# A change to a kernel

A Trainium2 kernel in raw Bass. Each change is traced through the code before it is run; then its result is given, and at the end why.

## The inputs

From the reference program:

~~~python
kernel_name = 'mk_gps_d2_gnn_r8_052da7'
~~~

The reference program's inputs, by name, type and shape:

~~~text
x: float32 [6250, 256]
src: int32 [200000]
dst: int32 [200000]
edge_type_8: int32 [200000]
L0_gnn_Wp: float32 [256, 256]
L0_gnn_a_src: float32 [1, 8, 32]
L0_gnn_a_trg: float32 [1, 8, 32]
L0_gnn_Wskip: float32 [256, 256]
L0_gnn_bias: float32 [256]
L0_mix_Wq: float32 [256, 256]
L0_mix_Wk: float32 [256, 256]
L0_mix_Wv: float32 [256, 256]
L0_mix_Wm: float32 [256, 256]
L0_mix_W1: float32 [512, 512]
L0_mix_W2: float32 [512, 256]
L0_mix_g1: float32 [256]
L0_mix_b1: float32 [256]
L0_mix_g2: float32 [256]
L0_mix_b2: float32 [256]
L0_ffn_W_fx: float32 [256, 512]
L0_ffn_b_fx: float32 [512]
L0_ffn_W_x: float32 [256, 512]
L0_ffn_b_x: float32 [512]
L0_ffn_W_slice: float32 [64, 64]
L0_ffn_b_slice: float32 [64]
L0_ffn_W_q: float32 [64, 64]
L0_ffn_W_k: float32 [64, 64]
L0_ffn_W_v: float32 [64, 64]
L0_ffn_W_out: float32 [512, 256]
L0_ffn_b_out: float32 [256]
L0_ffn_temperature: float32 [1, 8, 1, 1]
L1_gnn_weight: float32 [8, 256, 256]
L1_gnn_bias: float32 [256]
L1_mix_Wqkv: float32 [768, 256]
L1_mix_bqkv: float32 [768]
L1_mix_Wproj: float32 [256, 256]
L1_mix_bproj: float32 [256]
L1_mix_temperature: float32 [1, 8, 1, 1]
L1_ffn_gate_w: float32 [256, 8]
L1_ffn_gate_b: float32 [8]
L1_ffn_W1: float32 [8, 256, 512]
L1_ffn_b1: float32 [8, 512]
L1_ffn_W2: float32 [8, 512, 256]
L1_ffn_b2: float32 [8, 256]
~~~

## The kernel

This version passes the check below. Parts that the changes do not touch are left out, as marked.

~~~python
import struct
from contextlib import ExitStack
import concourse.bass as bass
from concourse import mybir
ALU = mybir.AluOpType
ACT = mybir.ActivationFunctionType
AX = mybir.AxisListType
F32 = mybir.dt.float32
BF16 = mybir.dt.bfloat16
I32 = mybir.dt.int32
I16 = mybir.dt.int16
RMAX = bass.bass_isa.ReduceOp.max
N, C, E = 6250, 256, 200000
P = 125
NT = N // P
# ... lines 16 to 19 left out
G = 13
# ... lines 21 to 23 left out
TW = C + H
# ... lines 25 to 39 left out
        body(n - n % w + u, u)
def in_units_last(eng, body):
    for n in range(2):
        body(n, n, False)
    with eng.Fori(1, NT // 2 - 1) as i:
        for u in range(2):
            body(i * 2 + u, u, False)
    for n in range(NT - 2, NT):
        body(n, n % 2, n == NT - 1)
def first(unit):
    return isinstance(unit, int) and unit == 0
def later(unit, w=2):
    return not (isinstance(unit, int) and unit < w)
def constants(nc, m):
    sb = m.sb
    m.ident = sb("ident", [128, 128], F32)
    m.ones = sb("ones", [128, 128], F32)
    m.count_p = sb("count_p", [128, P], F32)
    m.ones3 = sb("ones3", [3, 128], BF16)
    m.s_const = m.sem("s_const")
    with m.block() as block:
        @block.gpsimd
        def _(pool):
            pool.memset(m.ident[:, :], 0.0).then_inc(m.s_const, 1)
            pool.memset(m.ones[:, :], 1.0).then_inc(m.s_const, 1)
            pool.memset(m.ones3[:, :], 1.0)
            pool.iota(m.count_p[:, :], [[1, P]], base=0, channel_multiplier=0,
                      allow_small_or_imprecise_dtypes=True)
            pool.wait_ge(m.s_const, 2)
            pool.affine_select(out=m.ident[:, :], in_=m.ident[:, :], compare_op=ALU.not_equal, fill=1.0,
                               base=0, pattern=[[-1, 128]], channel_multiplier=1)
def three_terms(dve, m, row, rest, term, out):
    dve.tensor_copy(term, row)
    dve.drain()
    dve.tensor_scalar(out, term, m.ident[0:3, 0:1], None, ALU.mult)
    dve.tensor_tensor(rest, row, term, ALU.subtract)
    dve.drain()
    for k in (1, 2):
        dve.tensor_copy(term, rest)
        dve.drain()
        dve.scalar_tensor_tensor(out=out, in0=term, scalar=m.ident[0:3, k:k + 1], in1=out, op0=ALU.mult, op1=ALU.add)
        if k == 1:
            dve.tensor_tensor(rest, rest, term, ALU.subtract)
        dve.drain()
def row_sums(dve, m, n):
    dve.bn_stats(m.tmp[:, 6 * n:6 * n + 6], m.x[:, n, :])
def row_statistics(nc, m, mean, rstd, tmp, name):
    six = tmp[:, 0:NT * 6].rearrange("p (t s) -> p t s", s=6)
    d = tmp[:, NT * 6:NT * 7]
    v = tmp[:, NT * 7:NT * 8]
    s_var, s_std = m.sem(f"s_var_{name}"), m.sem(f"s_std_{name}")
    with m.block() as block:
        @block.vector
        def _(dve):
            dve.tensor_tensor(mean[:, :], six[:, :, 1], six[:, :, 4], ALU.add)
            dve.tensor_tensor(d, six[:, :, 1], six[:, :, 4], ALU.subtract)
            dve.tensor_tensor(v, six[:, :, 2], six[:, :, 5], ALU.add)
            dve.drain()
            dve.tensor_scalar(mean[:, :], mean[:, :], 0.5, None, ALU.mult)
            dve.scalar_tensor_tensor(out=d, in0=d, scalar=0.25, in1=d, op0=ALU.mult, op1=ALU.mult)
            dve.tensor_scalar(v, v, 1.0 / C, LN_EPS, ALU.mult, ALU.add)
            dve.drain()
            dve.tensor_tensor(v, v, d, ALU.add).then_inc(s_var, 1)
            dve.wait_ge(s_std, 1)
            dve.reciprocal(rstd[:, :], v)
        @block.scalar
        def _(act):
            act.wait_ge(s_var, 1)
            act.activation(v, v, ACT.Sqrt).then_inc(s_std, 1)
def weave(plan, **streams):
    for name in plan:
        next(streams[name], None)
FS = 2048
KEY_BIT = 0x20000000
NOWHERE = 63 * 128 + 127
LOCAL = range(1, 12)
ACROSS = range(12, 19)
TURNS = 2 * len(ACROSS) + 1
MASKS = 2
PAIRS = NT // 2
# ... lines 120 to 125 stand in the diff
    m.spare_no = hold("spare_no", [128, NT, 2], I32)
    m.spare_node = hold("spare_node", [128, NT, 2], I32)
    p_i = hold("p_i", [128, 1], I32)
    bit = hold("bit", [128, 8], I32)
    sign = hold("sign", [128, 8], F32)
    s_iota = m.sem("s_sort_iota")
    with m.block() as block:
        @block.gpsimd
        def _(pool):
            pool.iota(p_i[:, :], [[0, 1]], base=0, channel_multiplier=1).then_inc(s_iota, 1)
            pool.iota(m.spare_no[:, :, :], [[0, NT], [128, 2]], base=0, channel_multiplier=1).then_inc(s_iota, 1)
            pool.iota(m.spare_node[:, :, :], [[128, NT], [0, 2]], base=NOBODY, channel_multiplier=0).then_inc(s_iota, 1)
        @block.vector
        def _(dve):
            dve.memset(bit[:, 7:8], 0)
            dve.wait_ge(s_iota, 3)
            for k in range(7):
                dve.tensor_scalar(bit[:, k:k + 1], p_i[:, :], k, 1, ALU.logical_shift_right, ALU.bitwise_and)
            dve.drain()
            dve.tensor_scalar(sign[:, :], bit[:, :], -2.0, 1.0, ALU.mult, ALU.add)
            dve.drain()
            dve.tensor_copy(m.flip[:, 0:1], sign[:, 0:1])
            dve.tensor_scalar(m.flip[:, 1:2], sign[:, 0:1], -1.0, None, ALU.mult)
            dve.tensor_tensor(m.flip[:, 2:9], sign[:, 0:7], sign[:, 1:8], ALU.mult)
def pair_at(slot, step):
# ... lines 151 to 158 stand in the diff
        bits = lambda x: x.bitcast(I32)
        Q = FS // 4
        keys = [sb(f"keys{u}", [128, FS], F32) for u in range(3)]
        upper = sb("upper", [128, FS // 2], F32)
        bank = [ps(f"bank{k}", [128, 512]) for k in range(4)]
        p_n, p_c = bank[0], bank[1]
        s_load, s_prep, s_mask, s_count, s_wide, s_need, s_cols, s_turned, s_upper, s_kept = (
            sem("se_" + x) for x in ("s_load", "s_prep", "s_mask", "s_count", "s_wide", "s_need", "s_cols", "s_turned",
                                     "s_upper", "s_kept"))
        s_fill, s_node_t, s_src = sem("se_s_fill"), sem("se_s_node_t"), sem("se_s_src")
        xnt = sb("xnt", [128, 2, N], F32)
        w_q, w_m = sb("mq_w_q", [128, 2, C], F32), sb("mq_w_m", [128, 2, C], F32)
        rstd1 = sb("rstd1", [P, NT], F32)
        eps = sb("eps", [P, 1], F32)
        p_t, p_a, p_b, p_kv = (ps(f"rowbank{k}", [128, 512]) for k in range(4))
        s_x, s_wp, s_wq, s_w1, s_zero, s_wsc, s_pad, s_eps = (sem("ro_" + x) for x in (
            "s_x", "s_wp", "s_wq", "s_w1", "s_zero", "s_wsc", "s_pad", "s_eps"))
        s_var0, s_std0, s_norm0 = (sem("ro_" + x) for x in ("s_var0", "s_std0", "s_norm0"))
        s_xn, s_tr, s_xt, s_mb, s_ma, s_kmin, s_kexp, s_sc, s_kv, s_mkv, s_act, s_blocks = (sem("pr_" + x) for x in (
            "s_xn", "s_tr", "s_xt", "s_mb", "s_ma", "s_kmin", "s_kexp", "s_sc", "s_kv", "s_mkv", "s_act", "s_blocks"))
        s_out = [sem(f"pr_s_out{u}") for u in range(2)]
        s_q, s_min, s_exp, s_qf, s_num, s_mn, s_tm, s_mt, s_o, s_var, s_std, s_norm, s_xm, s_tz, s_zt, s_h, s_relu, s_y = (
            sem("mi_" + x) for x in ("s_q", "s_min", "s_exp", "s_qf", "s_num", "s_mn", "s_tm", "s_mt", "s_o", "s_var",
                                     "s_std", "s_norm", "s_xm", "s_tz", "s_zt", "s_h", "s_relu", "s_y"))
        s_yvar, s_ystd, s_ynorm, s_hn, s_used = (sem("mi_" + x) for x in ("s_yvar", "s_ystd", "s_ynorm", "s_hn", "s_used"))
        w_ps = sb("w_ps", [128, 2, 2 * C], F32)
        w_kv = sb("w_kv", [128, 2, 2 * C], F32)
        w_sc = sb("w_sc", [128, 2, 2 * H], F32)
        a_row = sb("a_row", [128, 2, C], F32)
        skip_b = sb("skip_b", [1, C], F32)
        prep = ExitStack()
        pb = lambda name, shape, dt: prep.enter_context(nc.sbuf_tensor(name, shape, dt))
        key_a, key_b, key_c, tile_i = (pb(x, [P, EC], I32) for x in ("key_a", "key_b", "key_c", "tile_i"))
        tile16 = pb("tile16", [P, EC], BF16)
        mask = [pb(f"mask{u}", [P, EC], BF16) for u in range(2)]
        pick = pb("pick", [P, NT, NT], BF16)
        count = pb("count", [NT, 1], F32)
        wide = pb("wide", [NT, 128], F32)
        need = pb("need", [128, NT], I32)
        live = pb("live", [128, NT, 2], I32)
        spare = pb("spare", [128, NT, 2], I32)
        prep.close()
        early = ExitStack()
        eb = lambda name, shape: early.enter_context(nc.sbuf_tensor(name, shape, F32))
        prod = eb("prod", [128, 2, 2, C])
        xn = [eb(f"xn{u}", [P, C]) for u in range(2)]
        row = [eb(f"row{u}", [P, TW]) for u in range(2)]
        skip = [eb(f"skip{u}", [P, C]) for u in range(2)]
        kmin = [eb(f"kmin{u}", [P, C]) for u in range(2)]
        kf = [eb(f"kf{u}", [P, C]) for u in range(2)]
        vf = [eb(f"vf{u}", [P, 2, 129]) for u in range(2)]
        pad_row = eb("pad_row", [1, TW])
        zero = eb("zero", [128, 258])
        early.close()
        kv = sb("mq_kv", [128, 2, 132], F32)
        qmin = sb("mq_qmin", [128, 2, 2 * P], F32)
        qf = sb("mq_qf", [128, 2, 2 * P], F32)
        z = sb("mq_z", [P, 2, 2, 4], F32)
        mn = sb("mq_mn", [P, 2, C], F32)
        mt = sb("mq_mt", [128, 2, 2, P], F32)
        xm = sb("mm_xm", [P, 2, C], F32)
        zt = sb("mm_zt", [128, 2, 2 * P], F32)
        ht = sb("mm_ht", [128, 4, 2 * P], F32)
        hn = sb("ma_hn", [P, 2, C], F32)
        w1 = sb("mm_w1", [128, 4, 2 * C], F32)
        w2 = sb("mm_w2", [128, 4, C], F32)
        gb = sb("mm_gb", [128, 2, 2], F32)
        gb2 = sb("ma_gb", [P, 2, C], F32)
        six, ysix = sb("mi_six", [P, 2, 6], F32), sb("mi_ysix", [P, 2, 6], F32)
        small, ysmall = sb("mi_small", [P, 6, 2], F32), sb("mi_ysmall", [P, 6, 2], F32)
        plan = early_plan()
        def sums_of(dve, rows_of, six_of, small_of, s_out_var):
            for j in range(2):
                dve.bn_stats(six_of[:, j, :], rows_of[0:P, C * j:C * j + C])
            dve.drain()
            dve.tensor_tensor(small_of[:, 0, :], six_of[:, :, 1], six_of[:, :, 4], ALU.add)
            dve.tensor_tensor(small_of[:, 1, :], six_of[:, :, 1], six_of[:, :, 4], ALU.subtract)
            dve.tensor_tensor(small_of[:, 2, :], six_of[:, :, 2], six_of[:, :, 5], ALU.add)
            dve.drain()
            dve.scalar_tensor_tensor(out=small_of[:, 1, :], in0=small_of[:, 1, :], scalar=0.25, in1=small_of[:, 1, :],
# ... lines 239 to 247 left out
        with m.block() as block:
            @block.sync
            def _(sp):
                def sort_work():
# ... lines 252 to 267 left out
                    for k in range(2 * COUNTED):
# ... lines 269 to 275 left out
                    for k in range(SORTED):
                        yield
                def row_work():
                    sp.wait_ge(s_zero, 3)
                    sp.dma_start(m.table0[N:N + 1, :], pad_row[:, :]).then_inc(s_pad, 16)
                    sp.dma_start(w1[:, :, :], a["L0_mix_W1"].rearrange("(c p) n -> p c n", p=128)).then_inc(s_w1, 16)
                    sp.dma_start(w2[:, :, :], a["L0_mix_W2"].rearrange("(c p) n -> p c n", p=128)).then_inc(s_w1, 16)
                    for c in range(2):
                        sp.dma_start(gb[:, 0, c:c + 1], a["L0_mix_g1"][128 * c:128 * c + 128].rearrange("(p o) -> p o", o=1)).then_inc(s_w1, 16)
                        sp.dma_start(gb[:, 1, c:c + 1], a["L0_mix_b1"][128 * c:128 * c + 128].rearrange("(p o) -> p o", o=1)).then_inc(s_w1, 16)
                    sp.dma_start(gb2[:, 0, :], a["L0_mix_g2"].rearrange("(o c) -> o c", o=1).broadcast_to((P, C))).then_inc(s_w1, 16)
                    sp.dma_start(gb2[:, 1, :], a["L0_mix_b2"].rearrange("(o c) -> o c", o=1).broadcast_to((P, C))).then_inc(s_w1, 16)
# ... lines 288 to 301 left out
                weave(plan, sort=sort_work(), rows=row_work())
# ... lines 303 to 307 left out
            def _(dve):
                def sort_work():
# ... lines 310 to 369 left out
                    for s in range(1):
# ... lines 371 to 373 left out
                        def compare(at, j, lo, hi, turned=None):
                            i = buf[at][:, lo:hi].rearrange("p (k two j) -> p k two j", two=2, j=j)
                            low, high = i[:, :, 0, :], i[:, :, 1, :]
                            if turned is not None:
# ... lines 378 to 475 left out
                def row_work():
# ... lines 477 to 513 left out
                    for n in range(NT + 1):
                        if n >= 1:
                            e = n - 1
                            dve.wait_ge(s_kexp, e + 1)
                            dve.scalar_tensor_tensor(out=kf[e % 2][:, :], in0=p_b[0:P, 0:C], scalar=0.0,
                                                     in1=kf[e % 2][:, :], op0=ALU.max, op1=ALU.add).then_inc(s_kv, 1)
                        yield
                        if n < NT:
                            u = n % 2
                            dve.wait_ge(s_mb, n + 1)
                            dve.tensor_scalar(kmin[u][:, :], p_b[0:P, 0:C], 0.0, None, ALU.min).then_inc(s_kmin, 1)
# ... lines 525 to 532 left out
                    for g in range(2):
                        for h in range(4):
                            r = slice(32 * h, 32 * h + 32)
                            dve.tensor_copy(kv[r, g, 32 * h:32 * h + 32], p_kv[r, 129 * g + 32 * h:129 * g + 32 * h + 32])
                            ins = dve.tensor_copy(kv[r, g, 128 + h:129 + h], p_kv[r, 129 * g + 128:129 * g + 129])
# ... lines 538 to 544 left out
                    for slot in range(-LEAD, SPAN * PAIRS + TAIL):
                        i = pair_at(slot, 13)
                        if i is not None:
                            dve.wait_ge(s_ystd, i + 1)
                            norm_of(dve, ysmall, s_ynorm)
                        i = pair_at(slot, 1)
                        if i is not None:
                            dve.wait_ge(s_num, i + 1)
                            for j, p_m in enumerate((p_a, p_kv)):
# ... lines 554 to 558 left out
                            for j, p_m in enumerate((p_a, p_kv)):
# ... lines 560 to 565 left out
                        i = pair_at(slot, 3)
                        if i is not None:
                            dve.wait_ge(s_o, i + 1)
                            sums_of(dve, p_a, six, small, s_var)
                        i = pair_at(slot, 4)
                        if i is not None:
                            dve.wait_ge(s_std, i + 1)
                            norm_of(dve, small, s_norm)
                        i = pair_at(slot, 12)
                        if i is not None:
                            dve.wait_ge(s_y, i + 1)
                            sums_of(dve, p_b, ysix, ysmall, s_yvar)
                        i = pair_at(slot, 14)
                        if i is not None:
                            if i == 0:
                                dve.wait_ge(s_w1, 128)
                            dve.wait_ge(s_hn, i + 1)
# ... lines 583 to 587 left out
                        i = pair_at(slot, 15)
                        if i is not None:
                            dve.tensor_tensor(m.x[:, 2 * i:2 * i + 2, :], m.x[:, 2 * i:2 * i + 2, :], hn[:, :, :],
                                              ALU.add).then_inc(s_used, 1)
                        i = pair_at(slot, -2)
                        if i is not None:
# ... lines 594 to 596 left out
                        i = pair_at(slot, -1)
                        if i is not None:
# ... lines 599 to 602 left out
                weave(plan, sort=sort_work(), rows=row_work())
            @block.scalar
            def _(act):
                def sort_work():
                    for k in range(2 * COUNTED):
# ... lines 608 to 629 left out
                def row_work():
# ... lines 631 to 640 left out
                    for n in range(NT):
                        u = n % 2
                        act.wait_ge(s_tr, n + 1)
                        act.copy(xnt[:, :, n * P:n * P + P], p_t[:, 0:2 * P].rearrange("p (c n) -> p c n", c=2)).then_inc(s_xt, 1)
# ... lines 645 to 651 left out
                        act.copy(vf[u][:, :, 0:128], p_b[0:P, C:2 * C].rearrange("p (g v) -> p g v", g=2))
# ... lines 653 to 665 left out
                    for slot in range(-LEAD, SPAN * PAIRS + TAIL):
                        i = pair_at(slot, 12)
                        if i is not None:
                            act.wait_ge(s_yvar, i + 1)
                            act.activation(ysmall[:, 3, :], ysmall[:, 3, :], ACT.Sqrt).then_inc(s_ystd, 1)
                        i = pair_at(slot, 13)
                        if i is not None:
# ... lines 673 to 675 left out
                            for j in range(2):
                                ins = act.activation(hn[:, j, :], p_b[0:P, C * j:C * j + C], ACT.Identity,
                                                     scale=ysmall[:, 4, j:j + 1], bias=ysmall[:, 5, j:j + 1])
                            ins.then_inc(s_hn, 1)
                        i = pair_at(slot, 1)
                        if i is not None:
                            act.wait_ge(s_tm, i + 1)
                            act.copy(mt[:, :, :, :].rearrange("p c j n -> p (c j n)"), p_t[:, 0:4 * P]).then_inc(s_mt, 1)
                        i = pair_at(slot, 3)
                        if i is not None:
                            act.wait_ge(s_var, i + 1)
                            act.activation(small[:, 3, :], small[:, 3, :], ACT.Sqrt).then_inc(s_std, 1)
                        i = pair_at(slot, 4)
                        if i is not None:
# ... lines 690 to 694 left out
                            if i == 0:
                                act.wait_ge(s_w1, 128)
                            act.wait_ge(s_tz, i + 1)
                            for c in range(2):
                                ins = act.activation(zt[:, c, :], p_t[:, 2 * P * c:2 * P * c + 2 * P], ACT.Identity,
                                                     scale=gb[:, 0, c:c + 1], bias=gb[:, 1, c:c + 1])
                            ins.then_inc(s_zt, 1)
                        i = pair_at(slot, 5)
                        if i is not None:
# ... lines 704 to 707 left out
                        i = pair_at(slot, -2)
                        if i is not None:
# ... lines 710 to 713 left out
                        for half, p_h in enumerate((p_b, p_kv)):
                            i = pair_at(slot, 6 + 2 * half)
                            if i is not None:
# ... lines 717 to 719 left out
                                act.activation(ht[:, 2 * half:2 * half + 2, :].rearrange("p c n -> p (c n)"),
                                               p_h[:, 0:4 * P], ACT.Relu).then_inc(s_relu, 1)
                        yield
                weave(plan, sort=sort_work(), rows=row_work())
            @block.tensor
            def _(pe):
# ... lines 726 to 729 left out
                            for k in range(4):
                                at = 128 * k
                                mm = pe.transpose(bank[q][:, at:at + 128], src[:, Q * q + at:Q * q + at + 128], m.ident[:, :])
                            mm.then_inc(s_turned, 1)
                    for s in range(2):
                        yield
                        yield
                        for b in range(NT):
                            pe.wait_ge(s_mask, NT * s + b + 1)
                            for c in range(4):
                                mm = pe.matmul(p_n[0:NT, 0:400], pick[:, b, :], mask[b % 2][:, 400 * c:400 * c + 400],
                                               start=b == 0 and c == 0, stop=b == NT - 1 and c == 3)
                            mm.then_inc(s_count, 1)
                            if b % MASKS == MASKS - 1:
                                yield
                        pe.wait_ge(s_wide, s + 1)
                        pe.matmul(p_c[:, 0:NT], wide[:, :], m.ident[0:NT, 0:NT], start=True, stop=True).then_inc(s_need, 1)
                        yield
                        yield
                    for s in range(1):
                        buf = [keys[2], keys[1]]
                        for k in range(len(LOCAL) * (len(LOCAL) + 1) // 2):
                            yield
                        n = sum(LOCAL) % 2
                        for ph in ACROSS:
                            turn(TURNS * s + 2 * (ph - 12), buf[n])
                            yield
                            n = (n + ph - 11) % 2
                            for b in range(ph - 12, -1, -1):
                                if b == 0:
                                    turn(TURNS * s + 2 * (ph - 12) + 1, buf[n])
                                yield
                            n = (n + 11) % 2
                            for k in range(11):
                                if k == 10 and ph == 18:
                                    turn(TURNS * s + TURNS - 1, buf[n])
                                yield
                        yield
                        yield
                def row_work():
                    for k in range(5):
                        yield
                    pe.wait_ge(s_zero, 3)
                    pe.matmul(p_kv[:, 0:258], zero[:, 0:128], zero[:, :], start=True, stop=False, skip_group_check=True)
                    pe.wait_ge(s_wp, 112)
                    pe.wait_ge(s_wsc, 2)
                    yield
                    def fold(n):
                        pe.wait_ge(s_kv, n + 1)
                        for g in range(2):
                            mm = pe.matmul(p_kv[:, 129 * g:129 * g + 129], kf[n % 2][:, 128 * g:128 * g + 128],
                                           vf[n % 2][:, g, :], start=False, stop=False, skip_group_check=True)
                        mm.then_inc(s_mkv, 1)
                    for n in range(NT):
                        pe.wait_ge(s_xn, n + 1)
                        if n >= 1:
                            pe.wait_ge(s_sc, n)
                        for c in range(2):
                            mm = pe.transpose(p_t[:, c * P:c * P + P], xn[n % 2][:, c * 128:c * 128 + 128], m.ident[0:P, 0:P])
                        mm.then_inc(s_tr, 1)
                        pe.wait_ge(s_xt, n + 1)
                        if n >= 1:
                            pe.wait_ge(s_kv, n)
                        for c in range(2):
                            pe.matmul(p_b[0:P, :], xnt[:, c, n * P:n * P + P], w_kv[:, c, :], start=c == 0, stop=c == 1)
                        for c in range(2):
                            mm = pe.matmul(p_t[0:P, 256:256 + 2 * H], xnt[:, c, n * P:n * P + P], w_sc[:, c, :],
                                           start=c == 0, stop=c == 1)
                        mm.then_inc(s_mb, 1)
                        yield
                        if n >= 1:
                            fold(n - 1)
                            pe.wait_ge(s_act, n)
                        pe.matmul(p_a[0:P, :], xnt[:, 0, n * P:n * P + P], w_ps[:, 0, :], start=True, stop=False)
                        pe.matmul(p_a[0:P, C:2 * C], m.ones[0:1, 0:P], skip_b[:, :], start=False, stop=False)
                        pe.matmul(p_a[0:P, :], xnt[:, 1, n * P:n * P + P], w_ps[:, 1, :], start=False, stop=True
                                  ).then_inc(s_ma, 1)
                        yield
                    fold(NT - 1)
                    yield
# ... lines 810 to 816 stand in the diff
                            pe.wait_ge(s_qf, i + 1)
                            if i >= 1:
                                pe.wait_ge(s_relu, 2 * i)
                            for j, p_m in enumerate((p_a, p_kv)):
                                for g in range(2):
                                    mm = pe.matmul(p_m[0:P, 132 * g:132 * g + 132], qf[:, g, P * j:P * j + P], kv[:, g, :],
                                                   start=True, stop=True)
                            mm.then_inc(s_num, 1)
                        i = pair_at(slot, 1)
                        if i is not None:
                            pe.wait_ge(s_mn, i + 1)
                            for c in range(2):
                                for j in range(2):
                                    at = (2 * c + j) * P
                                    mm = pe.transpose(p_t[:, at:at + P], mn[:, j, 128 * c:128 * c + 128], m.ident[0:P, 0:P])
                            mm.then_inc(s_tm, 1)
                            pe.wait_ge(s_mt, i + 1)
                            for j in range(2):
                                for c in range(2):
# ... lines 836 to 843 stand in the diff
                                    at = (2 * c + j) * P
                                    mm = pe.transpose(p_t[:, at:at + P], xm[:, j, 128 * c:128 * c + 128], m.ident[0:P, 0:P])
                            mm.then_inc(s_tz, 1)
                        for o in range(4):
# ... lines 848 to 861 stand in the diff
                            i = pair_at(slot, 9 + j)
                            if i is not None:
                                pe.wait_ge(s_relu, 2 * i + 2)
                                for c in range(4):
                                    mm = pe.matmul(p_b[0:P, C * j:C * j + C], ht[:, c, P * j:P * j + P], w2[:, c, :],
                                                   start=c == 0, stop=c == 3)
                                if j == 1:
                                    mm.then_inc(s_y, 1)
                        i = pair_at(slot, -LEAD)
                        if i is not None:
                            if i >= 1:
                                pe.wait_ge(s_zt, i)
                            for o in range(2):
                                for c in range(2):
                                    mm = pe.matmul(p_t[:, 2 * P * o:2 * P * o + 2 * P], w_q[:, c, 128 * o:128 * o + 128],
                                                   xnt[:, c, 2 * P * i:2 * P * i + 2 * P], start=c == 0, stop=c == 1)
                            mm.then_inc(s_q, 1)
                        yield
                weave(plan, sort=sort_work(), rows=row_work())
class Together:
    def __init__(self):
        self.parts = {k: [] for k in ("sync", "scalar", "vector", "tensor")}
        self.at = -1
    def __enter__(self):
        self.at += 1
        for k in self.parts:
            self.parts[k].append(None)
        return self
    def __exit__(self, *e):
        return False
    def sync(self, f):
        self.parts["sync"][self.at] = f
    def scalar(self, f):
        self.parts["scalar"][self.at] = f
    def vector(self, f):
        self.parts["vector"][self.at] = f
    def tensor(self, f):
        self.parts["tensor"][self.at] = f
    def run(self, nc, m):
        s_met = m.sem(f"s_met{m.next_block()}")
        def all_of(eng, fs):
            for k, f in enumerate(fs):
                if f is not None:
                    f(eng)
                eng.drain().then_inc(s_met, 1)
                eng.wait_ge(s_met, 4 * (k + 1))
        with nc.Block() as block:
            @block.sync
            def _(sp):
                all_of(sp, self.parts["sync"])
            @block.scalar
            def _(act):
                all_of(act, self.parts["scalar"])
            @block.vector
            def _(dve):
                all_of(dve, self.parts["vector"])
            @block.tensor
            def _(pe):
                all_of(pe, self.parts["tensor"])
def in_rings(eng, body):
    for n in range(NG):
        body(n, n % 6, n // 3)
def rounds(n, u, each):
    return (n // 2 + 1) * each if isinstance(n, int) else (n - u) * (each // 2) + each
def tiles_of(nc, engine, tile_of, n):
    return nc.values_load_multi_w_load_instructions(tile_of[0:1, bass.ds(n * G, G)], engines=[engine],
                                                    min_val=0, max_val=NT - 1,
                                                    skip_runtime_bounds_check_because="the sort masks a tile number to "
                                                    "six bits and takes its minimum with NT - 1")[1]
def score_bounds(nc, m, acc, smax):
    with ExitStack() as ctx:
        sb, ps, sem = m.scope(nc, ctx)
        top = sb("sb_top", [P, H], F32)
        less = sb("sb_less", [P, NT, H], F32)
        rest = [sb(f"sb_rest{k}", [P, NT, H], F32) for k in range(2)]
        s_top, s_all = sem("sb_s_top"), sem("sb_s_all")
        bound = m.score[:, :, 0:H]
        with m.block() as block:
            @block.vector
            def _(dve):
# ... lines 942 to 944 left out
                left = m.score[:, :, H:2 * H]
                for k in range(3):
                    term = m.terms[:, :, H * (k + 1):H * (k + 2)]
                    dve.tensor_copy(term, left)
                    if k < 2:
                        dve.drain()
                        dve.tensor_tensor(rest[k][:, :, :], left, term, ALU.subtract)
                        dve.drain()
                        left = rest[k][:, :, :]
# ... lines 954 to 975 left out
def attend(nc, m, row_i, node_f, acc, smax):
    with ExitStack() as ctx:
        sb, ps, sem = m.scope(nc, ctx)
        rows = [sb(f"at_rows{u}", [128, G, TW], F32) for u in range(3)]
# ... lines 980 to 999 left out
        with m.block() as block:
            @block.gpsimd
            def _(pool):
                pool.iota(minus_p[:, :], [[0, 1]], base=0, channel_multiplier=-1,
                          allow_small_or_imprecise_dtypes=True).then_inc(s_p, 1)
                for n in range(NG):
                    for q, gs in parts:
                        if n >= 3:
                            pool.wait_ge(s_agg, (n - 3) * G + gs[-1] + 1)
                        for g in gs:
                            pool.indirect_dma_start(out=rows[n % 3][:, g, :], out_offset=None, in_=m.table0,
# ... lines 1011 to 1025 left out
            def _(act):
# ... lines 1027 to 1048 left out
                for n in range(NG):
                    act.wait_ge(s_diff, n + 1)
                    act.activation(rows[n % 3][:, :, C:TW], diff[:, :, :], ACT.Exp).then_inc(s_exp, 1)
# ... lines 1052 to 1057 left out
            def _(dve):
# ... lines 1059 to 1090 left out
                def step(n, w, lap):
# ... lines 1092 to 1100 left out
                    dve.tensor_tensor(zs[:, :, :], rows[v][:, :, C:TW], own[:, :, :], ALU.add)
# ... lines 1102 to 1109 left out
                    def scale_rows(q):
                        gs = parts[q][1]
                        part = rows[v][:, gs[0]:gs[-1] + 1, :]
# ... lines 1113 to 1134 left out
            def _(pe):
# ... lines 1136 to 1150 left out
                for n in range(NG):
                    for g in range(G):
# ... lines 1153 to 1158 left out
                        pe.matmul(p_a[k % BANKS][0:P, 0:TW], hot[n % 2][:, g, :], rows[n % 3][:, g, :],
# ... lines 1160 to 1233 left out
def slice_logits_weights(nc, m, a, w_log, b_log):
    with ExitStack() as ctx:
# ... lines 1236 to 1248 left out
        p_b = ps("sw_p_b", [128, 512])
        s_zero, s_w, s_t, s_xt, s_p = (sem("sw_" + x) for x in ("s_zero", "s_w", "s_t", "s_xt", "s_p"))
        with m.block() as block:
# ... lines 1252 to 1261 left out
            def _(dve):
# ... lines 1263 to 1278 left out
                dve.tensor_tensor(b, p_b[0:3, :].rearrange("p (h g) -> p h g", h=H),
# ... lines 1280 to 1285 left out
            def _(pe):
# ... lines 1287 to 1293 left out
                for o in range(4):
# ... lines 1295 to 1297 left out
                    mm = pe.matmul(p_b[0:3, 128 * o:128 * o + 128], b_x[:, o, :], two[:, :], start=True, stop=True)
                mm.then_inc(s_p, 1)
def slice_weights(nc, m, w_log, b_log, swt, sx):
    with ExitStack() as ctx:
# ... lines 1302 to 1314 left out
        with m.block() as block:
# ... lines 1316 to 1368 left out
            def _(pe):
                pe.wait_ge(s_zero, 1)
                for o in range(4):
                    pe.matmul(p_s[o][:, 0:C + 1], zero[:, 0:128], zero[:, :], start=True, stop=False, skip_group_check=True)
# ... lines 1373 to 1389 left out
                for n in range(NT):
# ... lines 1391 to 1400 left out
                    for o in range(4):
                        mm = pe.matmul(p_s[o][:, 0:C + 1], w[n % 2][:, 128 * o:128 * o + 128], xn[n % 3][:, :],
                                       start=False, stop=False, skip_group_check=True)
# ... lines 1404 to 1560 left out
def table_plan():
    plan, done, sort_steps = [], 0, SORTED - sum(LOCAL)
    for n in range(NT):
        plan.append("rows")
        while done < sort_steps * (n + 1) // (NT - 2) and done < sort_steps:
            plan.append("sort")
            done += 1
    return plan + ["sort"] * (sort_steps - done)
def relation_table(nc, m, w, row_i, node_f):
    with ExitStack() as ctx:
# ... lines 1571 to 1585 left out
        plan = table_plan()
        with m.block() as block:
# ... lines 1588 to 1597 left out
            def _(act):
# ... lines 1599 to 1642 left out
                weave(plan, sort=sort_work(), rows=row_work())
            @block.vector
            def _(dve):
# ... lines 1646 to 1697 left out
                weave([x for x in plan if x == "sort"], sort=sort_work())
            @block.tensor
            def _(pe):
# ... lines 1701 to 1747 left out
                weave(plan, sort=sort_work(), rows=row_work())
# ... lines 1749 to 1754 left out
RING = 13
# ... lines 1756 to 1759 left out
def relational_plan():
    pairs, early = CH // 2, 11 * (QUAD_AT + 1) // 2
    few, many = early / ((QUAD_AT + 1) * SLOTS), (pairs - early) / ((len(MIX_FRAMES) - QUAD_AT - 1) * SLOTS)
    plan, due, bank = [], 0.0, []
    for f in MIX_FRAMES:
        for t in range(SLOTS):
            due += few if f < QUAD_AT else many
            while len(bank) < min(int(due), pairs):
                plan.append("edges")
                bank.append(len(bank) % 2)
            plan.append("rows")
    while len(bank) < pairs:
        plan.append("edges")
        bank.append(len(bank) % 2)
    free = [max([j for j in range(i) if bank[j] == bank[i]], default=-1) + 1 for i in range(pairs)]
    return plan, bank, free
def relational_mix(nc, m, a, row_i, node_f, acc):
    with ExitStack() as ctx:
        sb, ps, sem = m.scope(nc, ctx)
        rows = sb("ag_rows", [128, RING, 2, C], F32)
# ... lines 1780 to 1825 left out
        plan, bank, free = relational_plan()
        with nc.Block() as block:
            @block.gpsimd
            def _(pool):
                for i in range(CH // 2):
                    if i >= RING:
                        pool.wait_ge(s_agg, i - RING + 1)
                    for j in range(2):
                        pool.indirect_dma_start(out=rows[:, i % RING, j, :], out_offset=None, in_=m.table1,
# ... lines 1835 to 1849 left out
            def _(act):
# ... lines 1851 to 1910 left out
                weave([x for x in plan if x == "rows"], rows=row_work())
            @block.vector
            def _(dve):
                def unit_scale(at, guard_scale):
# ... lines 1915 to 1918 left out
                    if guard_scale is None:
# ... lines 1920 to 2049 left out
                weave(plan, edges=edge_work(), rows=row_work())
            @block.tensor
            def _(pe):
                add = lambda out, l, r: pe.matmul(out, l, r, start=False, stop=False, skip_group_check=True)
# ... lines 2054 to 2085 left out
                def row_work():
                    for f in MIX_FRAMES:
                        k, q = f + 1, f - QUAD_AT + 2
                        o, n, e = f - 1, f - QUAD_AT, f - QUAD_AT - 1
                        for t in range(SLOTS):
# ... lines 2091 to 2143 left out
                            if 0 <= n < NT:
                                if t == 0:
# ... lines 2146 to 2150 left out
                                    pe.matmul(p_y[n % 2][0:P, 0:2 * HALF], m.ones3[:, 0:P],
                                              v_sum[:, :, :].rearrange("p g v -> p (g v)"),
                                              start=True, stop=False, skip_group_check=True)
# ... lines 2154 to 2176 left out
                def edge_work():
                    for i in range(CH // 2):
# ... lines 2179 to 2183 left out
                        for j in range(2):
                            mm = pe.matmul(p_edge[bank[i]][0:P, C * j:C * j + C], hot[i // 2 % 2][:, 2 * (i % 2) + j, :],
                                           rows[:, i % RING, j, :], start=True, stop=True)
# ... lines 2187 to 2190 left out
                for p_z in p_n + p_m[1:]:
                    pe.matmul(p_z[:, :], zero[:, 0:128], zero, start=True, stop=False, skip_group_check=True)
                weave(plan, edges=edge_work(), rows=row_work())
# ... lines 2194 to 2204 left out
FH = 512
NE = 8
# ... lines 2207 to 2214 left out
def experts(nc, m, a, out):
    with ExitStack() as ctx:
        sb, ps, sem = m.scope(nc, ctx)
        w1 = sb("ex_w1", [128, 2, NE, FH], F32)
# ... lines 2219 to 2234 left out
        before = sb("ex_before", [P, NE, NE], F32)
# ... lines 2236 to 2254 left out
        p_h = [ps(f"ex_p_h{k}", [128, 512]) for k in range(2)]
        p_y = [ps(f"ex_p_y{k}", [128, 512]) for k in range(2)]
        p_pre, p_tot = p_h
# ... lines 2258 to 2268 left out
        def experts_of(engine, g):
            return nc.values_load_multi_w_load_instructions(
                chunk_e[0:1, MG * g:MG * g + MG], engines=[engine], min_val=0, max_val=NE - 1,
                skip_runtime_bounds_check_because="the number of an expert is a count from 0, made at most NE - 1")[1]
        with m.block() as block:
            @block.sync
            def _(sp):
                sp.dma_start(w_g[:, :, :], a["L1_ffn_gate_w"].rearrange("(c p) e -> p c e", p=128)).then_inc(s_g, 16)
                sp.dma_start(b_g[:, :], a["L1_ffn_gate_b"].rearrange("(o e) -> o e", o=1).broadcast_to((P, NE))).then_inc(s_g, 16)
                for c in range(2):
                    sp.dma_start(w1[:, c, :, :], a["L1_ffn_W1"][:, 128 * c:128 * c + 128, :].rearrange("e p n -> p e n")).then_inc(s_w, 16)
# ... lines 2280 to 2348 left out
            def _(dve):
# ... lines 2350 to 2451 left out
                for c in range(-3, MC):
                    if 0 <= c + 2 < MC:
# ... lines 2454 to 2461 left out
                        dve.tensor_tensor(hid[k % 2], p_h[k % 2][:, :],
# ... lines 2463 to 2482 left out
            def _(pe):
# ... lines 2484 to 2519 left out
                def hidden(c, e):
                    pe.wait_ge(s_xtc, c + 1)
                    if c >= 2:
                        pe.wait_ge(s_hid, c - 1)
                    for k in range(2):
                        mm = pe.matmul(p_h[c % 2][:, :], xtc[c % 2][:, k, :],
                                       w1[:, k, bass.ds(e, 1), :].rearrange("p o n -> p (o n)"), start=k == 0, stop=k == 1)
                    mm.then_inc(s_h, 1)
# ... lines 2528 to 2546 left out
                for c in range(-3, MC):
                    if 0 <= c + 2 < MC:
# ... lines 2549 to 2551 left out
                        hidden(k, lists[k // MG][k % MG])
# ... lines 2553 to 2558 left out
def program(nc, a, out):
    with ExitStack() as ctx:
        m = Shared()
        m.sb = lambda name, shape, dt: ctx.enter_context(nc.sbuf_tensor(name, shape, dt))
        m.sem = lambda name: ctx.enter_context(nc.semaphore(name))
# ... lines 2564 to 2570 left out
        def phase_semaphore(name):
            spent.append(nc.alloc_semaphore(name))
# ... lines 2573 to 2684 left out
~~~

## The check

Each version is built for the chip and then run in the instruction-level simulator with its race detector on. The run must end, and the outputs must be finite and agree with the reference within bounds. A version can fail by a data race, a semaphore race, a deadlock, NaN or inf, wrong values, a read of memory that it has not written, or a refusal by the build. The simulator fills memory that was never written with NaN and refuses most reads of bytes that still belong to an earlier tile.

## Change 1, to the kernel above

~~~diff
--- before.py
+++ after.py
@@ -120,6 +120,7 @@
 SPAN = 10
 LEAD = 3
 TAIL = 6
+SORT_SLOTS = (4, 5, 6, 7, 9)
 COUNTED = 2 + NT // MASKS + 2
 SORTED = len(LOCAL) * (len(LOCAL) + 1) // 2 + sum(1 + ph - 11 + 1 + 10 for ph in ACROSS) + 2
 def sort_constants(nc, m, hold):
@@ -151,8 +152,15 @@
     i, s = divmod(slot - step, SPAN)
     return i if s == 0 and 0 <= i < PAIRS else None
 def early_plan():
-    plan = ["sort"] * (2 * COUNTED) + ["rows", "rows", "sort"] * SORTED
-    return plan + ["rows"] * max(0, 6 + 2 * NT + 2 + LEAD + SPAN * PAIRS + TAIL + 1 - 2 * SORTED)
+    first_rows = 6 + 2 * NT + 2
+    plan = ["sort"] * (2 * COUNTED) + ["rows", "rows", "sort"] * (first_rows // 2)
+    left = SORTED - first_rows // 2
+    for slot in range(-LEAD, SPAN * PAIRS + TAIL):
+        plan.append("rows")
+        if slot % SPAN in SORT_SLOTS and left > 0:
+            plan.append("sort")
+            left -= 1
+    return plan + ["sort"] * left + ["rows"]
 def sorts_and_rows(nc, m, a, row_i, node_f):
     with ExitStack() as ctx:
         sb, ps, sem = m.scope(nc, ctx)
@@ -810,7 +818,15 @@
                     yield
                     pe.wait_ge(s_sc, NT)
                     pe.wait_ge(s_wq, 32)
+                    pe.wait_ge(s_w1, 128)
                     pe.wait_ge(s_blocks, 1)
+                    def hidden(i, o, from_c):
+                        at = 2 * P * (o % 2)
+                        for c in (from_c, from_c + 1):
+                            moving = xnt[:, c, 2 * P * i:2 * P * i + 2 * P] if c < 2 else zt[:, c - 2, :]
+                            mm = pe.matmul((p_b, p_kv)[o // 2][:, at:at + 2 * P], w1[:, c, 128 * o:128 * o + 128], moving,
+                                           start=c == 0 and o % 2 == 0, stop=c == 3, skip_group_check=True)
+                        return mm
                     for slot in range(-LEAD, SPAN * PAIRS + TAIL):
                         i = pair_at(slot, 0)
                         if i is not None:
@@ -836,8 +852,16 @@
                                     mm = pe.matmul(p_a[0:P, C * j:C * j + C], mt[:, c, j, :], w_m[:, c, :],
                                                    start=c == 0, stop=c == 1)
                             mm.then_inc(s_o, 1)
+                        i = pair_at(slot, 2)
+                        if i is not None:
+                            for o in (2, 3):
+                                hidden(i, o, 0)
                         i = pair_at(slot, 4)
                         if i is not None:
+                            if i >= 1:
+                                pe.wait_ge(s_hn, i)
+                            for o in (0, 1):
+                                hidden(i, o, 0)
                             pe.wait_ge(s_xm, i + 1)
                             for c in range(2):
                                 for j in range(2):
@@ -848,14 +872,7 @@
                             i = pair_at(slot, 5 + o)
                             if i is not None:
                                 pe.wait_ge(s_zt, i + 1)
-                                if o == 0 and i >= 1:
-                                    pe.wait_ge(s_hn, i)
-                                p_h = (p_b, p_kv)[o // 2]
-                                at = 2 * P * (o % 2)
-                                for c in range(4):
-                                    moving = xnt[:, c, 2 * P * i:2 * P * i + 2 * P] if c < 2 else zt[:, c - 2, :]
-                                    mm = pe.matmul(p_h[:, at:at + 2 * P], w1[:, c, 128 * o:128 * o + 128], moving,
-                                                   start=c == 0, stop=c == 3)
+                                mm = hidden(i, o, 2)
                                 if o % 2 == 1:
                                     mm.then_inc(s_h, 1)
                         for j in range(2):
~~~

### Trace

1. The diff, hunk by hunk.
 - Hunk 1: adds `SORT_SLOTS = (4, 5, 6, 7, 9)`.
 - Hunk 2: rewrites `early_plan`, the interleave that every engine's `weave` uses. Touches no buffer.
 - Hunk 3: on PE, adds `pe.wait_ge(s_w1, 128)` before the slot loop and defines `hidden(i, o, from_c)`. It writes `p_b` for o 0, 1 and `p_kv` for o 2, 3, and reads `xnt`, `zt`, `w1`.
 - Hunk 4: at step 2, `hidden(i, 2, 0)` and `hidden(i, 3, 0)` write `p_kv`. At step 4, the wait on `s_hn` moves here, followed by `hidden` for o 0, 1 into `p_b`.
 - Hunk 5: at step 5+o, only c = 2, 3 remain. `s_hn` wait removed from there; `s_h` increments kept.

2. Does the plan keep its counts? NT = 50, so `first_rows` = 6 + 100 + 2 = 108. SORTED = 66 + (13+14+15+16+17+18+19 = 112) + 2 = 180. The old rows were 360 + max(0, 368 − 360) = 368. The new rows are 108 (54 groups of two) + 259 (slots −3 to 255) + 1 = 368. The sort entries are 54, then `left` = 126. Slots 0..249 offer 125 places, slots −3 and −1 (7 and 9 mod 10) two, and 254, 255 two more: 129 in all, so 126 fit and the tail adds none. Total 180 again, with the `2 * COUNTED` prefix unchanged. No generator is cut short relative to before.

3. Does PE align with the plan? PE row_work yields 5 + 1 + 2·50 + 2 = 108 times before the slots, so slot −3 runs on row 109, just where the loop in `early_plan` begins. The extra last "rows" lets the generator end.

4. Can the new interleave deadlock? All engines weave one plan, so a cycle needs a stream entry waiting on a later entry of another engine, or entries of one slot that wait on each other in crossed order. In the slots: PE step 0 waits `s_qf` (DVE step −1 by the printed order); PE step 1 waits `s_mn` and `s_mt` (DVE and ACT step 1); DVE step 3 waits `s_o` (PE step 1); ACT step 6 half 0 needs `s_h`, which o = 1 raises at step 6; ACT step 8 needs o = 3 at step 8; PE step 9 waits `s_relu` 2i+2 from step 8; DVE step 12 waits `s_y` from PE step 10. All point to the same or an earlier slot, and inside a slot none of these waits cross. Sort entries lie between whole slots. `turn` uses `bank[0..3]` and `keys`, while rows use the four `rowbank`s, so 8 banks are held apart. The inner sort waits are largely left out, but their order within the sort stream is unchanged.

5. The new `s_w1` wait: SP raises it by w1 16, w2 16, four gb loads 64, two gb2 loads 32 = 128. They are issued in SP's first rows entry after `s_zero` 3, without waiting for PE slots. 128 is the full sum, so no partial completion of one DMA can satisfy it. This closes `w1` being read at step 2 of pair 0, slot 2, before ACT's own wait at slot 4.

6. Does `w1` share bytes with live early buffers? It is allocated after `early.close()`, but neither its place nor its load changes. The plan still puts all 2·COUNTED counting entries before any rows. The load's conditions are untouched, and PE now waits for it sooner than its first read.

7. `p_kv` at step 2: is anyone still reading? Pair i's step 0 wrote columns 0..263 of `p_kv`. DVE step 1 reads them in the two `(p_a, p_kv)` loops to make `mn`. PE step 1 runs `pe.wait_ge(s_mn, i + 1)` one slot earlier. The increment itself is in left-out lines, but `mn[:, j, ...]` for j = 1 comes from `p_kv` and is what PE transposes, so it must follow the read. ACT's earlier Relu of `p_kv` (pair i−1, step 8) is covered by `pe.wait_ge(s_relu, 2 * i)` at step 0. For pair 0, the `kv` copies precede `qf` on DVE, and step 0 already overwrites the bank after `s_qf`.

8. Does anyone write `p_kv` between steps 2 and 8? Step 0 of pair i+1 is at slot 10i+10. For pair 1: partial at slot 12, completion at 17 and 18, Relu at 18, next step 0 at slot 20. `w_m` products go to `p_a`, transposes and q to `p_t`. Nothing intrudes. ACT lines 704 to 707 at step 5 are left out; the printed lines show no `p_kv` reader there.

9. `p_b` at step 4: pair i−1's y is written at slots 10i−1 and 10i, read by DVE at 10i+2 and by ACT at 10i+3, where `ins.then_inc(s_hn, 1)` sits on the last read. PE at 10i+4 waits `s_hn` ≥ i. DVE's bn_stats precedes `s_yvar`, on which ACT's Sqrt waits, so both readers are done. For i = 0 no y exists; the row phase's readers of `p_b` remain a question. DVE's kf read increments `s_kv` and `fold(NT - 1)` waits `s_kv` ≥ 50. ACT's vf copies need to precede the fold for their data, and `s_sc` ≥ NT is waited. Closed.

10. Could the earlier `s_hn` wait hang? It needs ACT slot 10i+3, which needs DVE step 13 at 10i+3 and ACT step 12 at 10i+2. None depends on PE slot 10i+4. DVE at 10i+3 does step 13 before step 3. At i = 24, slot 244, `s_hn` 24 comes from pair 23 at slot 243.

11. Do the accumulation bits survive? For o = 0: c = 0 has start true with M = 128, so it clears the whole 2 KiB bank on four quadrants and writes columns 0..249. c = 1 adds. For o = 1: c = 0 has start false; columns 250..499 have clear bits, so it overwrites, then c = 1 adds. The Trainium skill's PSUM page allows exactly this: `first_mm` on only the first matmul in the bank, with disjoint columns. At steps 5 and 6, c = 2, 3 add to set bits; no start occurs in between. Is stale data from y (columns 0..511) added in? No: its bits were cleared by o = 0's start.

12. Same for `p_kv`: o = 2 starts, o = 3 follows in the same step, and c = 2, 3 come at steps 7 and 8. Step 0's next start clears the bits after Relu. Had each o kept its own start, o = 3 would have cleared o = 2's open sum; `o % 2 == 0` prevents that. `stop` at c = 3 of o = 0, with o = 1 still open, changes nothing, since last_mm has no effect, and `skip_group_check=True` is on every such call.

13. Bank conflicts: o = 1 at step 6 writes `p_b` before Relu half 0, which waits `s_h`. That increment is on o = 1's c = 3, and matmuls finish in order, so o = 0 is complete too. For `p_kv`, the o = 3 increment serves likewise. No PE write of either bank follows until `s_relu`.

14. Inputs and shapes: `xnt` was fully written in the row phase (`s_xt` waited per tile), and pair i uses columns 250i..250i+249 of 6250. `zt` is read only after `s_zt` ≥ i+1, and its next overwrite waits on `s_tz` of pair i+1, behind PE's step 8. Outputs are [128, 250] fp32 ending at column 500 of 512. `hidden` returns `mm`, on which `then_inc(s_h, 1)` is placed. `w1` is indexed c 0..3, 128·o up to 512. All legal.

15. Weighing: no fault found. The riskiest new access is the step-2 write of `p_kv`, five slots earlier than before, closed by `pe.wait_ge(s_mn, i + 1)` at step 1; next is the shared start flag, closed by `start=c == 0 and o % 2 == 0`. The remaining doubt lies in left-out DVE and ACT lines. The forecast is that the version will pass.

Verdict before the run: it passes the check (chance of passing: 90 in 100).

### Result

The version passed the check. It also gave the right result on a Trainium2 chip.

## Why change 1 passed

A near version failed with a data race:

~~~text
RaceCondition: Single-core race (core 0)
READ(mm_w1) without proper synchronization with prior op WRITE(mm_w1) that updates ro_s_w1 to 16, but this READ only waited on ro_s_w1 >= 0. The prior op is SDMA packets on HWDGE queue of SP (qSPDynamicHW) engines 0,1,2,3,4,5,6,7,8,9,10,11,12,13,14,15 (#16 on engine 0).
Prior Instruction I-129 :  SP DMACopy out=[dt.float32@mm_w1_set:[[2048, 128], [512, 4], [1, 512]]] in=[dt.float32@in_L0_mix_W1_set:[[512, 128], [65536, 4], [1, 512]]] queue=qSPDynamicHW mode=Copy oob_is_err=True cce_op=AluOpType.bypass single_packet=False ant_dge_precooked=True  update:S[ro_s_w1]+=16
[cut]
~~~

From that version to this one:

~~~diff
--- before.py
+++ after.py
@@ -819,4 +819,5 @@
                     pe.wait_ge(s_sc, NT)
                     pe.wait_ge(s_wq, 32)
+                    pe.wait_ge(s_w1, 128)
                     pe.wait_ge(s_blocks, 1)
                     def hidden(i, o, from_c):
~~~

The change could most easily have broken at the first read of `w1` on the tensor engine. Before it, every `w1` matmul stood behind `pe.wait_ge(s_zt, i + 1)`. The scalar engine raises `s_zt` only after its own `act.wait_ge(s_w1, 128)` at slot 4, so the load was covered indirectly. The change calls `hidden(i, o, 0)` for o = 2, 3 at step 2, and for o = 0, 1 at step 4, before that pair's `s_zt` wait. Pair 0 thus reads `w1` from slot 2.

`pe.wait_ge(s_w1, 128)` before the slot loop closes this. Eight DMAs add 16 each, so 128 is reached only when all have landed.

The near version differs by that line alone. Its message names `READ(mm_w1)` against the load of `in_L0_mix_W1`, with `ro_s_w1 >= 0`: the reader had no wait on the semaphore. The reading instruction is cut from the message; it is likely the first `hidden` matmul. The ordering rule comes from the message, and the DMA page agrees that only the full completion count shows data landed.

The split sums also hold. `start=c == 0 and o % 2 == 0` clears each bank's bits once per pair's hidden sums, and the odd half overwrites its disjoint columns where bits are clear, as the PSUM page states.

The trace in hindsight. The forecast was right. Step 5 decided the case the near version exposes: it counts 128 and says the wait closes the slot 2 read. Steps 11 and 12 close the split accumulation, steps 7 and 9 the reuse of the banks. Step 15 names the `p_kv` write and the shared start flag as the riskiest points and leaves out the `w1` read, which the near version shows a single missing line breaks.

Parts of steps 4, 7, 9 and 13 rest on left-out lines: the placing of `s_mn`, the row-phase readers behind `s_sc`, and the scalar engine's wait on `s_h`. The pass leaves no race or hang there for the simulator, and the chip run gave the right result.

To carry over. When a matmul is split so that part of it moves ahead of a wait, list every operand which that wait covered indirectly through another engine, here the `w1` load behind `s_zt`, and find a wait that covers each, directly or through another engine, before the new first read.
